# A change to a kernel

A Trainium2 kernel in raw Bass. Each change is traced through the code before it is run; then its result is given, and at the end why.

## The inputs

From the reference program:

~~~python
kernel_name = 'mk_cond_resid_d1_seqx_r4_8652c8'
_drawn_inputs = setup_inputs
def setup_inputs(seed: int=0):
    np.random.seed(seed)
    _w = jnp.asarray
    def _rec_inputs():
        import jax
        import jax.numpy as jnp
        _rk = jax.random.key(seed)
        x = 0.0001044 + 1 * jax.random.normal(jax.random.fold_in(_rk, 1), (32, 256, 256), jnp.float32)
        _lenS = 256 - jax.random.randint(jax.random.fold_in(_rk, 7), (32,), 0, max(1, 256 // 4) + 1, jnp.int32)
        _lenS2 = 256 - jax.random.randint(jax.random.fold_in(_rk, 8), (32,), 0, max(1, 256 // 4) + 1, jnp.int32)
        cond_1024 = 0.00141218 + 0.997886 * jax.random.normal(jax.random.fold_in(_rk, 11), (32, 256), jnp.float32)
        return (x, cond_1024)
    x, cond_1024 = _rec_inputs()
    def _L0_cond_setup():
        import jax, jax.numpy as jnp
        import numpy as np
        B, T, C = (64, 128, 256)
        key = jax.random.key(seed)
        ks = jax.random.split(key, 17)
        s_in = 1.0 / np.sqrt(C)
        def lin(kw, kb, fan_in):
            s = 1.0 / np.sqrt(fan_in)
            W = jax.random.uniform(kw, (C, fan_in), jnp.float32, -s, s)
            b = jax.random.uniform(kb, (C,), jnp.float32, -s, s)
            return (W, b)
        Wxz, bxz = lin(ks[0], ks[1], C)
        Whz, bhz = lin(ks[2], ks[3], C)
        Wxr, bxr = lin(ks[4], ks[5], C)
        Whr, bhr = lin(ks[6], ks[7], C)
        Wxh, bxh = lin(ks[8], ks[9], C)
        Whh, bhh = lin(ks[10], ks[11], C)
        Whq, bhq = lin(ks[12], ks[13], C)
        X = jax.random.normal(ks[14], (B, T, C), jnp.float32)
        h0 = jax.random.normal(ks[15], (B, C), jnp.float32)
        return {'X': X, 'h0': h0, 'Wxz': Wxz, 'bxz': bxz, 'Whz': Whz, 'bhz': bhz, 'Wxr': Wxr, 'bxr': bxr, 'Whr': Whr, 'bhr': bhr, 'Wxh': Wxh, 'bxh': bxh, 'Whh': Whh, 'bhh': bhh, 'Whq': Whq, 'bhq': bhq}
    _L0_cond_all = _L0_cond_setup()
    _L0_cond_in = {k: v for k, v in _L0_cond_all.items() if k in ('Wxz', 'bxz', 'Whz', 'bhz', 'Wxr', 'bxr', 'Whr', 'bhr', 'Wxh', 'bxh', 'Whh', 'bhh', 'Whq', 'bhq')}
    del _L0_cond_all
    return {'x': x, 'cond_1024': cond_1024, 'L0_cond_Wxz': _L0_cond_in['Wxz'], 'L0_cond_bxz': _L0_cond_in['bxz'], 'L0_cond_Whz': _L0_cond_in['Whz'], 'L0_cond_bhz': _L0_cond_in['bhz'], 'L0_cond_Wxr': _L0_cond_in['Wxr'], 'L0_cond_bxr': _L0_cond_in['bxr'], 'L0_cond_Whr': _L0_cond_in['Whr'], 'L0_cond_bhr': _L0_cond_in['bhr'], 'L0_cond_Wxh': _L0_cond_in['Wxh'], 'L0_cond_bxh': _L0_cond_in['bxh'], 'L0_cond_Whh': _L0_cond_in['Whh'], 'L0_cond_bhh': _L0_cond_in['bhh'], 'L0_cond_Whq': _L0_cond_in['Whq'], 'L0_cond_bhq': _L0_cond_in['bhq']}
def setup_inputs(seed=0):
    import zlib
    import numpy as np
    out = dict(_drawn_inputs(seed))
    spreads = {}
    factors = {'L0_cond_bxz': 21.65,
     'L0_cond_Whz': 3.845,
     'L0_cond_bhz': 23.279,
     'L0_cond_Wxr': 8.0,
     'L0_cond_bxr': 64.0,
     'L0_cond_Whr': 40.972,
     'L0_cond_bhr': 64.0,
     'L0_cond_bxh': 3.155,
     'L0_cond_bhh': 3.53}
    for name, (base, spread) in spreads.items():
        noise = np.random.default_rng([zlib.crc32(name.encode()), seed]).standard_normal(out[name].shape)
        drawn = base * np.exp(spread * noise) if base else spread * noise
        out[name] = jnp.asarray(drawn.astype(out[name].dtype))
    for name, factor in factors.items():
        out[name] = (out[name] * factor).astype(out[name].dtype)
    return out
~~~

## The kernel

This version passes the check below.

~~~python
import concourse.bass as bass
from concourse import mybir
from contextlib import ExitStack
B = 32
T = 256
C = 256
P = 128
K = C // P
NQ = P // B
CS = 2
NC = T // CS
W = CS * B
SLOTS = 2 * CS
NIT = NC // 2
PAD = 2
DMA = 16
R, N, Z = range(3)
ROUNDS = 24
WCOLS = 192
AHEAD = [((1, 0),)] + [((0, 0), (1, 0), (1, 1))] * (SLOTS - 1)
def gru_kernel(nc, xt, xr, h0t, wx, whz, whr, whh, whq, bxh, bq, out):
    fp32 = mybir.dt.float32
    bf16 = mybir.dt.bfloat16
    ALU = mybir.AluOpType
    ACT = mybir.ActivationFunctionType
    ctx = ExitStack()
    with ctx:
        def sb(name, shape, dt=fp32):
            return ctx.enter_context(nc.sbuf_tensor(name, shape, dt))
        def banks(name, n):
            return ctx.enter_context(nc.psum_tensor(name, [P, n, 512], fp32))
        def sem(name):
            return ctx.enter_context(nc.semaphore(name))
        wx_sb = sb("wx_sb", [P, 3, K, C])
        whz_sb = sb("whz_sb", [P, K, C])
        whr_sb = sb("whr_sb", [P, K, C])
        whh_sb = sb("whh_sb", [P, K, C])
        whq_sb = sb("whq_sb", [P, K, C])
        bxh_sb = sb("bxh_sb", [P, 2, K, 3])
        b_sb = sb("b_sb", [P, K, 3])
        bq_sb = sb("bq_sb", [P, P])
        ones_sb = sb("ones_sb", [P, WCOLS], bf16)
        act_warm = sb("act_warm", [1, 1])
        res_seen = sb("res_seen", [1, 1])
        xt_sb = sb("xt_sb", [P, 2, K, W])
        xres_sb = sb("xres_sb", [P, 2, P])
        o_sb = sb("o_sb", [P, 2, P])
        h_sb = sb("h_sb", [P, K, SLOTS, B])
        r_sb = sb("r_sb", [P, K, B])
        rh_sb = sb("rh_sb", [P, K, B])
        z_sb = sb("z_sb", [P, K, B])
        zh_sb = sb("zh_sb", [P, K, B])
        c_sb = sb("c_sb", [P, K, B])
        u_sb = sb("u_sb", [P, K, B])
        r_ps = banks("r_ps", K)
        c_ps = banks("c_ps", K)
        z_ps = [banks(f"z_ps{p}", 1) for p in range(2)]
        y_ps = [banks(f"y_ps{p}", 1) for p in range(2)]
        s_wx = [sem(f"s_wx{gate}") for gate in (R, N, Z)]
        s_whz = sem("s_whz")
        s_whr = sem("s_whr")
        s_whh = sem("s_whh")
        s_whq = sem("s_whq")
        s_b = sem("s_b")
        s_bq = sem("s_bq")
        s_init = sem("s_init")
        s_xt = [sem(f"s_xt{p}") for p in range(2)]
        s_rows = [sem(f"s_rows{p}") for p in range(2)]
        s_ones = sem("s_ones")
        s_warm = sem("s_warm")
        s_bias = sem("s_bias")
        s_seed0 = sem("s_seed0")
        s_seed_r = sem("s_seed_r")
        s_seed_c = sem("s_seed_c")
        s_seed_z = sem("s_seed_z")
        s_seed_y = sem("s_seed_y")
        s_xt_used = sem("s_xt_used")
        s_r_ps = [sem(f"s_r_ps{o}") for o in range(K)]
        s_z_ps = sem("s_z_ps")
        s_c_ps = [sem(f"s_c_ps{o}") for o in range(K)]
        s_y_ps = sem("s_y_ps")
        s_r = [sem(f"s_r{o}") for o in range(K)]
        s_z = sem("s_z")
        s_c = [sem(f"s_c{o}") for o in range(K)]
        s_rh = [sem(f"s_rh{k}") for k in range(K)]
        s_u = [sem(f"s_u{k}") for k in range(K)]
        s_h = [sem(f"s_h{k}") for k in range(K)]
        s_zh = sem("s_zh")
        s_res = sem("s_res")
        block = ctx.enter_context(nc.Block())
        @block.sync
        def _(sp):
            sp.dma_start(xt_sb[:, 0], xt[PAD]).then_inc(s_xt[0], DMA)
            for gate in (R, N, Z):
                sp.dma_start(wx_sb[:, gate], wx[gate]).then_inc(s_wx[gate], DMA)
            sp.dma_start(xt_sb[:, 1], xt[PAD + 1]).then_inc(s_xt[1], DMA)
            sp.dma_start(bq_sb[:], bq).then_inc(s_bq, DMA)
            sp.dma_start(whq_sb[:], whq).then_inc(s_whq, DMA)
            for p in range(2):
                sp.dma_start(xres_sb[:, p], xr[p]).then_inc(s_rows[p], DMA)
            with sp.Fori(0, NIT) as i:
                for p in range(2):
                    c = i * 2 + p
                    sp.wait_ge(s_xt_used, c + 1)
                    sp.dma_start(xt_sb[:, p], xt[c + 2 + PAD]).then_inc(s_xt[p], DMA)
                    sp.wait_ge(s_res, c * CS + 2 * CS)
                    sp.dma_start(out[c], o_sb[:, p]).then_inc(s_rows[p], DMA)
                    sp.dma_start(xres_sb[:, p], xr[c + PAD]).then_inc(s_rows[p], DMA)
            for p in range(2):
                sp.wait_ge(s_res, (NC + p + 2) * CS)
                sp.dma_start(out[NC + p], o_sb[:, p]).then_inc(s_rows[p], DMA)
            for p in range(2):
                sp.wait_ge(s_xt[p], DMA * (NIT + 1))
                sp.wait_ge(s_rows[p], DMA * 2 * (NIT + 1))
        @block.scalar
        def _(act):
            act.dma_start(bxh_sb[:], bxh).then_inc(s_b, DMA)
            act.dma_start(h_sb[:, :, SLOTS - 1], h0t).then_inc(s_init, DMA)
            act.dma_start(whr_sb[:], whr).then_inc(s_whr, DMA)
            act.dma_start(whz_sb[:], whz).then_inc(s_whz, DMA)
            act.dma_start(whh_sb[:], whh).then_inc(s_whh, DMA)
            act.wait_ge(s_ones, 1)
            nc.scalar.activation(act_warm[:], ones_sb[0:1, 0:1], ACT.Sigmoid)
            def seed(ps, gate):
                return nc.scalar.copy(ps, b_sb[:, :, gate:gate + 1].to_broadcast([P, K, W]))
            def z_view(p):
                return z_ps[p][:, 0, 0:K * W].rearrange("p (o c) -> p o c", o=K)
            def seed_y(p):
                return nc.scalar.copy(y_ps[p][:, 0, 0:P], bq_sb[:])
            act.wait_ge(s_bias, 1)
            act.wait_ge(s_warm, 1)
            seed(r_ps[:, :, 0:W], R).then_inc(s_seed0, 1)
            seed(c_ps[:, :, 0:W], N).then_inc(s_seed0, 1)
            seed(c_ps[:, :, W:2 * W], N).then_inc(s_seed_c, CS)
            seed(z_view(0), Z).then_inc(s_seed0, 1)
            seed(z_view(1), Z).then_inc(s_seed_z, CS)
            act.wait_ge(s_warm, 2)
            act.wait_ge(s_bq, DMA)
            act.wait_ge(s_whq, DMA)
            seed_y(1).then_inc(s_seed_y, CS)
            with act.Fori(0, NIT) as i:
                for u in range(SLOTS):
                    t = i * SLOTS + u
                    p, s = divmod(u, CS)
                    here = slice(B * u, B * u + B)
                    for o in range(K):
                        act.wait_ge(s_r_ps[o], t + 1)
                        nc.scalar.activation(r_sb[:, o], r_ps[:, o, here], ACT.Sigmoid).then_inc(s_r[o], 1)
                    if s == 0:
                        seed(r_ps[:, :, W * (1 - p):W * (1 - p) + W], R).then_inc(s_seed_r, CS)
                    act.wait_ge(s_z_ps, t + 1)
                    nc.scalar.activation(z_sb[:], z_view(p)[:, :, B * s:B * s + B], ACT.Sigmoid).then_inc(s_z, 1)
                    if s == CS - 1:
                        act.wait_ge(s_res, t + CS)
                        seed_y(p).then_inc(s_seed_y, CS)
                    for o in range(K):
                        act.wait_ge(s_c_ps[o], t + 1)
                        nc.scalar.activation(c_sb[:, o], c_ps[:, o, here], ACT.Tanh).then_inc(s_c[o], 1)
                    if s == CS - 1:
                        act.wait_ge(s_xt[p], (i + 2) * DMA)
                        for o in range(K):
                            act.wait_ge(s_c[o], t + 1)
                        seed(c_ps[:, :, W * p:W * p + W], N).then_inc(s_seed_c, CS)
                        seed(z_view(p), Z).then_inc(s_seed_z, CS)
        @block.vector
        def _(dve):
            nc.vector.memset(ones_sb[:], 1.0).then_inc(s_ones, 1)
            dve.wait_ge(s_b, DMA)
            nc.vector.tensor_tensor(b_sb[:], bxh_sb[:, 0], bxh_sb[:, 1], ALU.add).then_inc(s_bias, 1)
            dve.wait_ge(s_init, DMA)
            for k in range(K):
                nc.vector.memset(u_sb[:, k], 0.0).then_inc(s_u[k], 1)
                nc.vector.memset(h_sb[:, k, CS], 0.0).then_inc(s_h[k], 1)
            nc.vector.memset(res_seen[:], 0.0).then_inc(s_res, CS)
            def residual(p, chunk, row_dmas):
                dve.wait_ge(s_rows[p], row_dmas)
                dve.wait_ge(s_y_ps, chunk + PAD + 1)
                nc.vector.tensor_tensor(o_sb[:, p], y_ps[p][:, 0, 0:P], xres_sb[:, p], ALU.add).then_inc(s_res, CS)
            with dve.Fori(0, NIT) as i:
                for u in range(SLOTS):
                    t = i * SLOTS + u
                    p, s = divmod(u, CS)
                    old = h_sb[:, :, (u - 1) % SLOTS]
                    new = h_sb[:, :, u]
                    for k in range(K):
                        dve.wait_ge(s_r[k], t + 1)
                        if u > 0:
                            dve.wait_ge(s_h[k], t + 1)
                        nc.vector.tensor_tensor(rh_sb[:, k], r_sb[:, k], old[:, k], ALU.mult).then_inc(s_rh[k], 1)
                    dve.wait_ge(s_z, t + 1)
                    nc.vector.tensor_tensor(zh_sb[:], z_sb[:], old, ALU.mult).then_inc(s_zh, 1)
                    for k in range(K):
                        dve.wait_ge(s_c[k], t + 1)
                        nc.vector.scalar_tensor_tensor(u_sb[:, k], z_sb[:, k], 1.0, c_sb[:, k],
                                                       ALU.subtract, ALU.mult, reverse0=True).then_inc(s_u[k], 1)
                    dve.wait_ge(s_zh, t + 1)
                    for k in range(K):
                        dve.wait_ge(s_u[k], t + 2)
                        nc.vector.tensor_tensor(new[:, k], zh_sb[:, k], u_sb[:, k], ALU.add).then_inc(s_h[k], 1)
                    if s == 0:
                        residual(p, i * 2 + p - PAD, i * (2 * DMA) + DMA)
            for p in range(2):
                residual(p, NC + p - PAD, NIT * (2 * DMA) + DMA)
        @block.tensor
        def _(pe):
            def mm(ps, weights, moving, start=False, **kw):
                return nc.tensor.matmul(ps, weights, moving, start=start, stop=False, skip_group_check=True, **kw)
            def columns(ps, cols, w, k, o, moving, start=False):
                for j in range(NQ):
                    last = mm(ps[B * j:B * j + B, cols], w[:, k, P * o + B * j:P * o + B * j + B], moving,
                              start=start, tile_position=(0, B * j))
                return last
            def x_piece(p, gate, piece):
                o, k = divmod(piece, K)
                if gate == Z:
                    ps, cols = z_ps[p][:, 0], slice(W * o, W * o + W)
                else:
                    ps, cols = (r_ps if gate == R else c_ps)[:, o], slice(W * p, W * p + W)
                return columns(ps, cols, wx_sb[:, gate], k, o, xt_sb[:, p, k])
            def y_piece(p, k):
                for j in range(NQ):
                    half, step = divmod(j, CS)
                    last = mm(y_ps[p][B * j:B * j + B, 0, 0:P], h_sb[:, k, CS * p + step], whq_sb[:, k, P * half:P * half + P],
                              tile_position=(0, B * j))
                return last
            def r_part(u, k, o, moving):
                return columns(r_ps[:, o], slice(B * u, B * u + B), whr_sb, k, o, moving)
            warm_banks = [ps[:, o] for ps in (r_ps, c_ps) for o in range(K)]
            warm_banks += [ps[p][:, 0] for ps in (z_ps, y_ps) for p in range(2)]
            pe.wait_ge(s_ones, 1)
            for ps in warm_banks:
                warm = mm(ps[:, 0:P], ones_sb[:, 0:P], ones_sb[:, 0:P], start=True)
            warm.then_inc(s_warm, 1)
            spare = y_ps[1][:, 0, 2 * P:2 * P + WCOLS]
            for n in range(ROUNDS):
                for j in range(NQ):
                    warm = mm(spare[B * j:B * j + B], ones_sb[:, B * j:B * j + B], ones_sb[:], start=True,
                              tile_position=(0, B * j))
                if n == ROUNDS - 2:
                    warm.then_inc(s_y_ps, 1)
            warm.then_inc(s_warm, 1)
            pe.wait_ge(s_xt[0], DMA)
            for gate in (R, N, Z):
                pe.wait_ge(s_seed0, gate + 1)
                if gate == N:
                    pe.wait_ge(s_seed_c, CS)
                pe.wait_ge(s_wx[gate], DMA)
                for o in range(K):
                    for k in range(K):
                        ps = z_ps[0][:, 0, W * o:W * o + W] if gate == Z else (r_ps if gate == R else c_ps)[:, o, 0:W]
                        last = mm(ps, wx_sb[:, gate, k, P * o:P * o + P], xt_sb[:, 0, k])
            last.then_inc(s_xt_used, 1)
            pe.wait_ge(s_whr, DMA)
            pe.wait_ge(s_init, DMA)
            for k, o in AHEAD[0]:
                r_part(0, k, o, h_sb[:, k, SLOTS - 1])
            pe.wait_ge(s_whz, DMA)
            pe.wait_ge(s_whh, DMA)
            pe.wait_ge(s_xt[1], DMA)
            with pe.Fori(1, T + 1, SLOTS) as first:
                for u in range(SLOTS):
                    done = first + u if u else first
                    p, s = divmod(u, CS)
                    q = 1 - p
                    old = h_sb[:, :, (u - 1) % SLOTS]
                    pieces = (2 * s, 2 * s + 1)
                    if u == 0:
                        pe.wait_ge(s_u[1], done)
                        r_part(u, 1, 0, u_sb[:, 1])
                        pe.wait_ge(s_h[0], done)
                        r_part(u, 0, 0, old[:, 0]).then_inc(s_r_ps[0], 1)
                        r_part(u, 0, 1, old[:, 0])
                        pe.wait_ge(s_h[1], done)
                        r_part(u, 1, 1, old[:, 1]).then_inc(s_r_ps[1], 1)
                    else:
                        pe.wait_ge(s_u[0], done)
                        r_part(u, 0, 0, u_sb[:, 0])
                        pe.wait_ge(s_u[1], done)
                        r_part(u, 1, 0, u_sb[:, 1]).then_inc(s_r_ps[0], 1)
                        r_part(u, 1, 1, u_sb[:, 1])
                        pe.wait_ge(s_h[0], done)
                        r_part(u, 0, 1, old[:, 0]).then_inc(s_r_ps[1], 1)
                    if s == 0:
                        pe.wait_ge(s_seed_c, done)
                    x_piece(q, N, pieces[0])
                    if u > 0:
                        pe.wait_ge(s_h[1], done)
                    for o in range(K):
                        for k in range(K):
                            z_mm = columns(z_ps[p][:, 0], slice(W * o + B * s, W * o + B * s + B), whz_sb, k, o, old[:, k])
                    z_mm.then_inc(s_z_ps, 1)
                    x_piece(q, N, pieces[1])
                    if s == 0:
                        pe.wait_ge(s_seed_z, done)
                    x_piece(q, Z, pieces[0])
                    for k in range(K):
                        pe.wait_ge(s_rh[k], done)
                        for o in range(K):
                            c_mm = columns(c_ps[:, o], slice(B * u, B * u + B), whh_sb, k, o, rh_sb[:, k])
                            if k == K - 1:
                                c_mm.then_inc(s_c_ps[o], 1)
                    x_piece(q, Z, pieces[1])
                    if s == 0:
                        pe.wait_ge(s_seed_r, done)
                    for piece in pieces:
                        x_mm = x_piece(q, R, piece)
                    if s == CS - 1:
                        x_mm.then_inc(s_xt_used, 1)
                    pe.wait_ge(s_zh, done)
                    for k, o in AHEAD[(u + 1) % SLOTS]:
                        r_part((u + 1) % SLOTS, k, o, zh_sb[:, k])
                    if s == 0:
                        pe.wait_ge(s_seed_y, done)
                    y_mm = y_piece(q, s)
                    if s == CS - 1:
                        y_mm.then_inc(s_y_ps, 1)
            pe.wait_ge(s_seed_y, T + 1)
            for k in range(K):
                pe.wait_ge(s_h[k], T + 1)
            for k in range(K):
                y_mm = y_piece(1, k)
            y_mm.then_inc(s_y_ps, 1)
def kernel(x, cond_1024, L0_cond_Wxz, L0_cond_bxz, L0_cond_Whz, L0_cond_bhz, L0_cond_Wxr, L0_cond_bxr,
           L0_cond_Whr, L0_cond_bhr, L0_cond_Wxh, L0_cond_bxh, L0_cond_Whh, L0_cond_bhh, L0_cond_Whq,
           L0_cond_bhq):
    import numpy as np
    import concourse.bacc as bacc
    from concourse.bass_utils import run_bass_kernel_spmd
    def contraction_first(w):
        return np.asarray(w).T.reshape(K, P, C).transpose(1, 0, 2)
    x = np.asarray(x)
    def gate_biases(*b):
        return np.stack([np.asarray(v) for v in b]).reshape(3, K, P).transpose(2, 1, 0)
    chunks = x.transpose(2, 1, 0).reshape(K, P, NC, W).transpose(2, 1, 0, 3)
    rows = x.reshape(B, NC, CS, K, P).transpose(1, 3, 2, 0, 4).reshape(NC, P, P)
    arrays = {
        "xt": np.pad(chunks, ((PAD, PAD), (0, 0), (0, 0), (0, 0))),
        "xr": np.pad(rows, ((PAD, 0), (0, 0), (0, 0))),
        "h0t": np.asarray(cond_1024).T.reshape(K, P, B).transpose(1, 0, 2),
        "wx": np.stack([contraction_first(w) for w in (L0_cond_Wxr, L0_cond_Wxh, L0_cond_Wxz)]),
        "whz": contraction_first(L0_cond_Whz),
        "whr": contraction_first(L0_cond_Whr),
        "whh": contraction_first(L0_cond_Whh),
        "whq": contraction_first(L0_cond_Whq),
        "bxh": np.stack([gate_biases(L0_cond_bxr, L0_cond_bxh, L0_cond_bxz),
                         gate_biases(L0_cond_bhr, L0_cond_bhh, L0_cond_bhz)], axis=1),
        "bq": np.repeat(np.asarray(L0_cond_bhq).reshape(K, P), CS * B, axis=0),
    }
    nc = bacc.Bacc("TRN2", target_bir_lowering=False, num_devices=1)
    args, feed = [], {}
    for name, a in arrays.items():
        a = np.ascontiguousarray(a)
        feed[f"in_{name}_dram"] = a
        args.append(nc.dram_tensor(f"in_{name}_dram", a.shape, mybir.dt.from_np(a.dtype),
                                   kind="ExternalInput").ap())
    args.append(nc.dram_tensor("out_dram", (NC + PAD, P, P), mybir.dt.float32, kind="ExternalOutput").ap())
    gru_kernel(nc, *args)
    r = run_bass_kernel_spmd(nc, [feed], core_ids=[0])
    rows = r.results[0]["out_dram"][PAD:]
    return rows.reshape(NC, K, CS, B, P).transpose(3, 0, 2, 1, 4).reshape(B, T, C)
~~~

## The check

Each version is built for the chip and then run in the instruction-level simulator with its race detector on. The run must end, and the outputs must be finite and agree with the reference within bounds. A version can fail by a data race, a semaphore race, a deadlock, NaN or inf, wrong values, a read of memory that it has not written, or a refusal by the build. The simulator fills memory that was never written with NaN and refuses most reads of bytes that still belong to an earlier tile. The race detector takes semaphore waits and drains, with what follows from them, as order. Queue order serves between TensorE's matmuls and transposes, except in the row-tile case below; on another engine it does not order a compute instruction's write after an earlier compute instruction's read, whatever the distance. It also counts as data races, when nothing orders them, two engines on one PSUM bank and 32-partition quadrant, reads included; two matmuls from different row tiles of one tiling mode into one bank and quadrant; and two Pool instructions in which different Q7 cores both read or both write the same 16 partitions, the cores being counted from each operand's start partition. A wait on an engine's compute instruction covers its earlier compute instructions. Most reads of SBUF or PSUM bytes last written under another tensor's name are refused, padding included.

## Change 1, to the kernel above

~~~diff
--- before.py
+++ after.py
@@ -133,7 +133,7 @@
             seed(c_ps[:, :, 0:W], N).then_inc(s_seed0, 1)
             seed(c_ps[:, :, W:2 * W], N).then_inc(s_seed_c, CS)
             seed(z_view(0), Z).then_inc(s_seed0, 1)
-            seed(z_view(1), Z).then_inc(s_seed_z, CS)
+            seed(z_view(1), Z).then_inc(s_seed_z, 1)
             act.wait_ge(s_warm, 2)
             act.wait_ge(s_bq, DMA)
             act.wait_ge(s_whq, DMA)
@@ -150,18 +150,19 @@
                         seed(r_ps[:, :, W * (1 - p):W * (1 - p) + W], R).then_inc(s_seed_r, CS)
                     act.wait_ge(s_z_ps, t + 1)
                     nc.scalar.activation(z_sb[:], z_view(p)[:, :, B * s:B * s + B], ACT.Sigmoid).then_inc(s_z, 1)
-                    if s == CS - 1:
-                        act.wait_ge(s_res, t + CS)
+                    if s == 0:
+                        act.wait_ge(s_res, t + 2 * CS)
                         seed_y(p).then_inc(s_seed_y, CS)
+                    else:
+                        act.wait_ge(s_xt[p], (i + 2) * DMA)
+                        seed(z_view(p), Z).then_inc(s_seed_z, CS)
                     for o in range(K):
                         act.wait_ge(s_c_ps[o], t + 1)
                         nc.scalar.activation(c_sb[:, o], c_ps[:, o, here], ACT.Tanh).then_inc(s_c[o], 1)
                     if s == CS - 1:
-                        act.wait_ge(s_xt[p], (i + 2) * DMA)
                         for o in range(K):
                             act.wait_ge(s_c[o], t + 1)
                         seed(c_ps[:, :, W * p:W * p + W], N).then_inc(s_seed_c, CS)
-                        seed(z_view(p), Z).then_inc(s_seed_z, CS)
         @block.vector
         def _(dve):
             nc.vector.memset(ones_sb[:], 1.0).then_inc(s_ones, 1)
@@ -254,6 +255,7 @@
             pe.wait_ge(s_init, DMA)
             for k, o in AHEAD[0]:
                 r_part(0, k, o, h_sb[:, k, SLOTS - 1])
+            pe.wait_ge(s_seed_z, 1)
             pe.wait_ge(s_whz, DMA)
             pe.wait_ge(s_whh, DMA)
             pe.wait_ge(s_xt[1], DMA)
@@ -263,7 +265,6 @@
                     p, s = divmod(u, CS)
                     q = 1 - p
                     old = h_sb[:, :, (u - 1) % SLOTS]
-                    pieces = (2 * s, 2 * s + 1)
                     if u == 0:
                         pe.wait_ge(s_u[1], done)
                         r_part(u, 1, 0, u_sb[:, 1])
@@ -281,36 +282,39 @@
                         pe.wait_ge(s_h[0], done)
                         r_part(u, 0, 1, old[:, 0]).then_inc(s_r_ps[1], 1)
                     if s == 0:
-                        pe.wait_ge(s_seed_c, done)
-                    x_piece(q, N, pieces[0])
+                        x_piece(q, Z, 0)
+                    else:
+                        x_piece(q, N, 1)
                     if u > 0:
                         pe.wait_ge(s_h[1], done)
                     for o in range(K):
                         for k in range(K):
                             z_mm = columns(z_ps[p][:, 0], slice(W * o + B * s, W * o + B * s + B), whz_sb, k, o, old[:, k])
                     z_mm.then_inc(s_z_ps, 1)
-                    x_piece(q, N, pieces[1])
-                    if s == 0:
-                        pe.wait_ge(s_seed_z, done)
-                    x_piece(q, Z, pieces[0])
+                    if s == 0:
+                        x_piece(q, Z, 1)
+                        pe.wait_ge(s_seed_c, done)
+                        x_piece(q, N, 0)
+                    else:
+                        x_piece(q, N, 2)
+                        x_piece(q, N, 3)
                     for k in range(K):
                         pe.wait_ge(s_rh[k], done)
                         for o in range(K):
                             c_mm = columns(c_ps[:, o], slice(B * u, B * u + B), whh_sb, k, o, rh_sb[:, k])
                             if k == K - 1:
                                 c_mm.then_inc(s_c_ps[o], 1)
-                    x_piece(q, Z, pieces[1])
+                    x_piece(q, Z, CS + s)
                     if s == 0:
                         pe.wait_ge(s_seed_r, done)
-                    for piece in pieces:
+                    for piece in (2 * s, 2 * s + 1):
                         x_mm = x_piece(q, R, piece)
                     if s == CS - 1:
                         x_mm.then_inc(s_xt_used, 1)
                     pe.wait_ge(s_zh, done)
                     for k, o in AHEAD[(u + 1) % SLOTS]:
                         r_part((u + 1) % SLOTS, k, o, zh_sb[:, k])
-                    if s == 0:
-                        pe.wait_ge(s_seed_y, done)
+                    pe.wait_ge(s_seed_y if s == 0 else s_seed_z, done)
                     y_mm = y_piece(q, s)
                     if s == CS - 1:
                         y_mm.then_inc(s_y_ps, 1)
~~~

### Trace

1. The diff in order.
 - ACT prologue: the seed of `z_view(1)` increments `s_seed_z` by 1 instead of 2.
 - ACT loop: `seed_y(p)` moves from `s == 1` to `s == 0`, and its wait changes from `s_res >= t + CS` to `s_res >= t + 2 * CS`. It still stands before the tanh loop. At `s == 1`, the `s_xt[p]` wait and `seed(z_view(p), Z)` move ahead of the tanh loop. The `s_c` waits stay only before the c seed.
 - PE prologue: a new `pe.wait_ge(s_seed_z, 1)`.
 - PE loop: `pieces` is dropped. At `s == 0` the Z pieces 0, 1 and 2 and N piece 0 are issued. At `s == 1` the N pieces 1, 2, 3 and Z piece 3 are issued. The `s_seed_c` wait moves later.
 - PE tail of a step: waits `s_seed_y` at `s == 0` and `s_seed_z` at `s == 1`.
 - No buffer, shape or DVE line changes.

2. Are all input pieces still issued once? Z: `x_piece(q, Z, 0)`, `x_piece(q, Z, 1)`, `x_piece(q, Z, CS + s)` with s=0 gives 2, and with s=1 gives 3. N: 0, then 1, 2, 3. R: 0, 1 then 2, 3. Each gate gets pieces 0 to 3 per chunk, all between the old chunk's end and the x_mm that increments `s_xt_used`. The set is complete.

3. Does the `s_seed_z` count fit? The prologue gives 1. ACT adds 2 at t=1, 3, 5, making 3, 5, 7. PE waits 1 before the loop, then at u=1 `done`=2 (met by 3), and at u=3 `done`=4 (met by 5). The last trip has t=255: `done`=256, value 1+2·128=257. Each wait is met exactly by the seed it needs: u=2 writes `z_ps[0]`, seeded at t=1, and the next u=0 writes `z_ps[1]`, seeded at t=3. On the first u=0, PE writes `z_ps[1]` after the prologue wait. These counts close.

4. Is N piece 0 still behind its seed? `pe.wait_ge(s_seed_c, done)` stands directly before `x_piece(q, N, 0)` at `s == 0`. Pieces 1 to 3 follow on the next step. At u=0 the value is 2 against 1; at u=2 it is 4 against 3. Nothing is exposed there.

5. How does `s_res` count? DVE adds `CS`=2 with the `res_seen` memset, then `residual(...)` adds 2 in every step with `s == 0`. After the memset the value is 2, after the residual of t=0 it is 4, and after that of t=2 it is 6. The old ACT wait at t=1 asked for 3, met by the 4 that DVE produces in step 0.

6. What does the new ACT wait ask for at t=0? `t + 2 * CS` is 4. The value 2 is there from the memset. The step from 2 to 4 can come only from the `residual(0, -2, ...)` call at u=0.

7. Can DVE reach that residual while ACT stands at its wait? The DVE lines for u=0, in order:
 - `dve.wait_ge(s_r[k], 1)`: ACT's sigmoids have been issued, so this passes.
 - `dve.wait_ge(s_z, 1)`: ACT's z sigmoid precedes the wait, so it passes and `s_zh` becomes 1.
 - `dve.wait_ge(s_c[k], 1)`: incremented only by the tanh activations `.then_inc(s_c[o], 1)`.
 - only after the `u_sb` and `new` writes comes `if s == 0: residual(...)`.
 ACT's tanh loop stands below `act.wait_ge(s_res, t + 2 * CS)` in program order. So ACT waits for a residual, and the residual stands behind DVE's wait for the tanh. Both streams stop.

8. Does any other line raise `s_res` or `s_c`? `s_res` is incremented by the memset and `residual` only; SP merely waits on it. `s_c` starts at 0 and has no prologue increment. The two residuals after the DVE loop are unreachable. DVE's queue executes in order: the Trainium skill's PSUM page describes ScalarE and VectorE queues as strict FIFO, so neither engine can pass its blocked instruction. No path breaks the cycle.

9. How far do the others get? PE at u=0 gets r, z, rh and c matmuls done, since `s_rh` and `s_zh` reach 1; `s_seed_y` is 2 against 1. At u=1 it stops on `s_u[0] >= 2`, where only the memset's 1 exists. SP stops on `s_res >= 4` for c=0. All streams are then waiting.

10. Is a middle trip relevant? At t=2 the ask is 6, while DVE's steps before residual(t=2) give 4: the same cycle in every `s == 0` step. The first one is never passed.

11. A second place: the moved `seed(z_view(p), Z)` at `s == 1`. The z sigmoid just before it reads the `B..2B` columns of both halves of that bank. Between them stands only `act.wait_ge(s_xt[p], (i + 2) * DMA)`. For p=0, the reload behind that value follows `s_xt_used >= 2i+1`, raised in the previous trip or prologue. For p=1, it follows 2i+2, raised by PE at u=1, ahead of the u=3 read. Neither covers the sigmoid of step t. The former position stood behind `act.wait_ge(s_c[o], t + 1)`, which covered it. By the check's rule, ACT queue order does not order a write after an earlier read, so this pair is unordered. It first occurs at t=1.

12. Could a race be met before the hang? In the prologue and step 0, the new accesses are PE's Z pieces 0 and 1 in `z_ps[1]`, while ACT reads `z_ps[0]`. The only ACT write to `z_ps[1]` is the prologue seed, covered by the new PE wait. `seed_y(0)` is never issued. The remaining `columns` calls stay in row tile 0. Nothing races before the stop.

13. Weighing: the cycle of steps 6 to 8 is certain on every schedule at t=0. The unordered z seed of step 11 lies at t=1, behind the blocked ACT wait, and is not reached. The forecast is a deadlock in the first step: ACT on `s_res >= 4`, DVE on `s_c[0] >= 1`.

Verdict before the run: it deadlocks (chance of passing: 2 in 100).

### Result

The version deadlocked.

~~~text
DeadlockException: Deadlock detected!
simulate(): machine quiescent with 42 timeline(s) still parked — deadlock:
  core 0 I-168: parked on SemWait { wait: SyncWait { sync_type: semaphore, id: 141, ant_name: Some("s_res"), wait_mode: sem_ge_reg, wait_value: None, wait_reg: Some("Activation_tmp_166") }, receive_overhead_ns: 4 }
  core 0 I-256: parked on SemWait { wait: SyncWait { sync_type: semaphore, id: 132, ant_name: Some("s_c0"), wait_mode: sem_ge_reg, wait_value: None, wait_reg: Some("DVE_tmp_247") }, receive_overhead_ns: 7 }
  core 0 I-589: parked on SemWait { wait: SyncWait { sync_type: semaphore, id: 136, ant_name: Some("s_u0"), wait_mode: sem_ge_reg, wait_value: None, wait_reg: Some("PE_tmp_586") }, receive_overhead_ns: 29 }
[cut]
~~~

## Trying a fix

Step 7 found it: I-168 is ACT's `s_res` wait for 4, I-256 DVE's `s_c0` wait for 1; PE's I-589 on `s_u0` follows. The `s_res` wait must stand below the tanh loop. Step 11's z seed also needs `s_z >= t + 1`.

~~~diff
--- before.py
+++ after.py
@@ -151,13 +151,14 @@
                     act.wait_ge(s_z_ps, t + 1)
                     nc.scalar.activation(z_sb[:], z_view(p)[:, :, B * s:B * s + B], ACT.Sigmoid).then_inc(s_z, 1)
-                    if s == 0:
-                        act.wait_ge(s_res, t + 2 * CS)
-                        seed_y(p).then_inc(s_seed_y, CS)
-                    else:
+                    if s == CS - 1:
                         act.wait_ge(s_xt[p], (i + 2) * DMA)
+                        act.wait_ge(s_z, t + 1)
                         seed(z_view(p), Z).then_inc(s_seed_z, CS)
                     for o in range(K):
                         act.wait_ge(s_c_ps[o], t + 1)
                         nc.scalar.activation(c_sb[:, o], c_ps[:, o, here], ACT.Tanh).then_inc(s_c[o], 1)
+                    if s == 0:
+                        act.wait_ge(s_res, t + 2 * CS)
+                        seed_y(p).then_inc(s_seed_y, CS)
                     if s == CS - 1:
                         for o in range(K):
~~~

With both tanh increments issued first, DVE reaches the residual and raises `s_res` to 4. The `s_z` wait orders the z seed after its reader. `s_seed_y` gives 2, 4, 6 against PE's 1, 3, 5 and ends at 258 against 257. The seed at t=0 may precede PE's wait for 1, but it follows the counted prologue increment through `s_r` and `s_res`. That early increment is the main remaining risk, and a small one. Chance of passing: 90 in 100.

The patched version passed the check.

The pass bears out that the cycle is gone with the y seed kept in the `s == 0` step; the patched version was not run on a chip. The patch cures the fault and gives up only that seed's place ahead of the tanh loop. No run tested the `s_z` wait alone. "The `s_res` wait must stand below the tanh loop" holds only at `s == 0`: at `s == 1` it stood above it before the change.

## Why change 1 failed

The rule comes from the code: each engine's stream runs in order, and a wait whose only increment lies behind a wait that in turn needs something issued below the first never ends. Before the change, ScalarE's wait stood at `s == 1` and asked for `t + CS`, a count left by the step before. A chip would hang too, since these waits are the kernel's own semaphore instructions.

The trace in hindsight. The forecast was right; steps 6 and 7 decided it, and step 9 named PE's parked wait on `s_u[0]`. Step 12 is false in "PE's Z pieces 0 and 1 in `z_ps[1]`": step 0 also issues `x_piece(q, Z, CS + s)`, piece 2, as step 2 had it. The same prologue wait covers it, so its conclusion stands. Step 11's z seed was never run without a covering wait, and is likely a race by the check's write-after-read rule. The patched version orders it with `act.wait_ge(s_z, t + 1)`.

To carry over. When a wait moves to an earlier step of one engine's loop, list what the engine that raises it must pass first, and check whether any of that is issued below the moved wait.
